# A change to a kernel

A Trainium2 kernel in Tile for eight cores. Each change is traced through the code before it is run; then its result is given, and at the end why.

## The inputs

From the reference program:

~~~python
kernel_name = 'mk_perceiver_d1_seqx_r8_755cec'
~~~

The reference program's inputs, by name, type and shape, before any split over the cores:

~~~text
x: bfloat16 [16, 64, 512]
ctx_4096: bfloat16 [16, 128, 512]
L0_xattn_Wq: bfloat16 [512, 4096]
L0_xattn_Wk: bfloat16 [512, 512]
L0_xattn_Wv: bfloat16 [512, 512]
L0_xattn_Wo: bfloat16 [4096, 512]
L0_attn_wq: bfloat16 [512, 512]
L0_attn_wk: bfloat16 [512, 512]
L0_attn_wv: bfloat16 [512, 512]
L0_attn_wo: bfloat16 [512, 512]
L0_ffn_router_weight: bfloat16 [64, 512]
L0_ffn_router_bias: bfloat16 [64]
L0_ffn_expert_bias: bfloat16 [64, 512]
~~~

## The kernel

This version passes the check below.

~~~python
import numpy as np
import ml_dtypes
import concourse.bass as bass
from concourse import mybir
from concourse.kernels.custom_comms.mesh import tile_mesh_allgather_device
BF = mybir.dt.bfloat16
F32 = mybir.dt.float32
ALU = mybir.AluOpType
ACTF = mybir.ActivationFunctionType
AX = mybir.AxisListType
NEG = -1.0e30
def input_shard_spec():
    return {
        "x": (("core_a", "core_b", "hbm"), None, None),
        "ctx_4096": (("core_a", "core_b", "hbm"), None, None),
    }
def _tables():
    inv = 1.0 / 10000.0 ** (np.arange(0, 16, 2).astype(np.float32) / 16)
    p = np.arange(128)
    t = np.arange(128) % 64
    f = inv[(p % 16) // 2][:, None] * t[None, :].astype(np.float32)
    cos = np.cos(f)
    sin = np.sin(f) * np.where(p % 2 == 0, -1.0, 1.0)[:, None]
    perm = np.zeros((128, 128), np.float32)
    perm[p, p ^ 1] = 1.0
    hm = (p[:, None] // 16 == np.arange(8)[None, :]).astype(np.float32)
    ident = np.eye(128, dtype=np.float32)
    q = np.arange(128) % 64
    k = np.arange(512) % 64
    cmask = np.where(k[None, :] <= q[:, None], 0.0, NEG)
    return np.concatenate([ident, perm, cos, sin, hm, cmask], 1).astype(ml_dtypes.bfloat16)
def kernel(tc, ins, outs):
    nc = tc.nc
    cb_d = nc.inline_tensor(_tables(), name="cbt")
    V, S, T, G = nc.vector, nc.scalar, nc.tensor, nc.gpsimd
    S.preload_act_table_set("natural_log_exp_and_others")
    with (
        tc.sbuf_pool(name="w", bufs=1) as wp,
        tc.sbuf_pool(name="wk", bufs=2) as kp,
        tc.sbuf_pool(name="st", bufs=4) as sp,
        tc.psum_pool(name="psy", bufs=1) as py,
    ):
        x = wp.tile([128, 512], BF, name="x")
        ctx = wp.tile([128, 2, 512], BF, name="ctx")
        idt = wp.tile([128, 128], BF, name="idt")
        cb = wp.tile([128, 904], BF, name="cb")
        wk = wp.tile([128, 4, 512], BF, name="wk")
        wv = wp.tile([128, 4, 512], BF, name="wv")
        wq = [[wp.tile([128, 4, 512], BF, name=f"wq{g}_{i}") for i in range(2)] for g in range(4)]
        wo = [[wp.tile([128, 4, 512], BF, name=f"wo{g}_{i}") for i in range(2)] for g in range(4)]
        wqr = ins["L0_xattn_Wq"].rearrange("(c p) n -> p c n", p=128)
        wor = ins["L0_xattn_Wo"].rearrange("(c p) n -> p c n", p=128)
        r4 = lambda n: ins[n].rearrange("(c p) n -> p c n", p=128)
        ld = nc.sync.dma_start
        ld(out=x[:], in_=ins["x"].rearrange("b s d -> (b s) d"))
        ld(out=idt[:], in_=cb_d[:, 0:128])
        ld(out=ctx[:], in_=ins["ctx_4096"].rearrange("b k d -> k b d"))
        ld(out=wv[:], in_=r4("L0_xattn_Wv"))
        ld(out=wk[:], in_=r4("L0_xattn_Wk"))
        for g in range(4):
            for i in range(2):
                o = g * 1024 + i * 512
                ld(out=wq[g][i][:], in_=wqr[:, :, o:o + 512])
        def ld_wo(g):
            for i in range(2):
                o = g * 8 + i * 4
                ld(out=wo[g][i][:], in_=wor[:, o:o + 4, :])
        ld_wo(0)
        ld_wo(1)
        aw = {}
        for n in ("wk", "wq"):
            aw[n] = wp.tile([128, 4, 512], BF, name="a" + n)
            ld(out=aw[n][:], in_=r4("L0_attn_" + n))
        ld_wo(2)
        ld_wo(3)
        rw = wp.tile([64, 512], BF, name="rw")
        rbB = wp.tile([128, 64], BF, name="rbB")
        eb = wp.tile([64, 512], BF, name="eb")
        ld(out=cb[:], in_=cb_d[:, 128:1032])
        ld(out=rw[:], in_=ins["L0_ffn_router_weight"][:, :])
        for n in ("wv", "wo"):
            aw[n] = wp.tile([128, 4, 512], BF, name="a" + n)
            ld(out=aw[n][:], in_=r4("L0_attn_" + n))
        ld(out=eb[:], in_=ins["L0_ffn_expert_bias"][:, :])
        ld(out=rbB[:], in_=ins["L0_ffn_router_bias"][:].unsqueeze(0).to_broadcast([128, 64]))
        ident = idt[:]
        perm = cb[:, 0:128]
        cosT = cb[:, 128:256]
        sinT = cb[:, 256:384]
        hm = cb[:, 384:392]
        cmask = cb[:, 392:904]
        epsc = wp.tile([128, 1], F32, name="epsc")
        V.memset(epsc[:], 1e-5)
        onep = wp.tile([128, 128], BF, name="onep")
        onem = wp.tile([128, 128], BF, name="onem")
        V.memset(onep[:], 1.0 / 512)
        V.memset(onem[:], -1.0 / 512)
        BUFS = {"a": 2, "s": 3, "pt": 1, "ot": 1, "m": 2, "t": 2, "z": 3}
        cur = [None]
        def bank(tag, shape, dt=F32, bufs=None):
            bufs = BUFS[tag]
            return cur[0].tile(shape, dt, tag=tag, name=tag, bufs=bufs)
        def ln_stats(src):
            st = sp.tile([128, 6], F32, name="bst")
            mv = sp.tile([128, 2], F32, name="mv")
            V.bn_stats(out=st[:], in_=src)
            V.bn_aggr(out=mv[:], in_=st[:])
            rstd = sp.tile([128, 1], F32, name="rstd")
            S.activation(rstd[:], mv[:, 1:2], ACTF.Ln, bias=epsc[:])
            S.activation(rstd[:], rstd[:], ACTF.Exp, scale=-0.5)
            return mv, rstd
        def ln_apply(out, src, mv, rstd):
            V.tensor_scalar(out, src, mv[:, 0:1], rstd[:], op0=ALU.subtract, op1=ALU.mult)
        def transpose4(dst_fn, src, tag="a"):
            pt = bank(tag, [128, 4, 128], BF)
            for c in range(4):
                T.transpose(pt[:, c, :], src[:, c * 128:(c + 1) * 128], ident)
            dst_fn(pt)
        NP = 6
        pbuf = [[wp.tile([128, 256], BF, name=f"pb{b}_{i}") for i in range(NP)] for b in range(2)]
        for i in range(NP):
            G.memset(pbuf[0][i][:, 192:256], 0.0)
            G.memset(pbuf[1][i][:, 0:64], 0.0)
        hsT = wp.tile([128, 4, 384], BF, name="hsT")
        xn = wp.tile([128, 512], BF, name="xn")
        vs = wp.tile([128, 3, 512], BF, name="vs")
        kt = wp.tile([128, 4, 384], BF, name="kt")
        y = py.tile([128, 4, 128], F32, name="y")
        sc = 1.0 / np.sqrt(128.0)
        qts, otss, pbs, ptsd = {}, {}, {}, {}
        pcount = [0, 0]
        def A(g, i):
            if i == 0:
                qts[g] = kp.tile([128, 2, 8, 64], BF, name="qt")
            ps = bank("a", [128, 4, 2, 64], bufs=1)
            for h in range(4):
                for c in range(4):
                    T.matmul(ps[:, h, :, :], wq[g][i][:, c, h * 128:(h + 1) * 128],
                             hsT[:, c, 128:256], start=(c == 0), stop=(c == 3))
            S.activation(qts[g][:, :, i * 4:(i + 1) * 4, :], ps[:].rearrange("p h b s -> p b h s"), ACTF.Copy, scale=sc)
        def B(u):
            g, b = divmod(u, 2)
            lo = 0 if b == 0 else 64
            pbs[u] = []
            for half in range(2):
                ss = bank("s", [128, 2, 192], bufs=4)
                for j in range(2):
                    hp = half * 2 + j
                    T.matmul(ss[:, j, :], qts[g][:, b, 2 * hp:2 * hp + 2, :], kt[:, g, b * 192:(b + 1) * 192], start=True, stop=True)
                nm = sp.tile([128, 2], F32, name="nm")
                V.tensor_reduce(nm[:], ss[:], axis=AX.X, op=ALU.max, negate=True)
                sm = sp.tile([128, 2], F32, name="sm")
                for j in range(2):
                    pb = pbuf[b][pcount[b] % NP]
                    pcount[b] += 1
                    pbs[u].append(pb)
                    S.activation(pb[:, lo:lo + 192], ss[:, j, :], ACTF.Exp, bias=nm[:, j:j + 1], scale=1.0,
                                 accum_out=sm[:, j:j + 1])
                rs = sp.tile([128, 2], F32, name="rs")
                V.reciprocal(rs[:], sm[:])
                for j in range(2):
                    pb = pbs[u][half * 2 + j]
                    V.tensor_scalar(pb[:, lo:lo + 192], pb[:, lo:lo + 192], rs[:, j:j + 1], None, op0=ALU.mult)
        def C(u):
            pt = bank("pt", [128, 2, 4, 128], BF, bufs=1)
            for hp in range(4):
                for blk in range(2):
                    T.transpose(pt[:, blk, hp, :], pbs[u][hp][:, blk * 128:(blk + 1) * 128], ident)
            ptsd[u] = kp.tile([128, 2, 512], BF, name="pts")
            V.tensor_copy(ptsd[u][:], pt[:].rearrange("p k j q -> p k (j q)"))
        def D(u):
            g, b = divmod(u, 2)
            if b == 0:
                otss[g] = kp.tile([128, 8, 2, 64], BF, name="ots")
            ot = bank("ot", [128, 8, 64], bufs=1)
            vi = (0, 1) if b == 0 else (1, 2)
            for blk in range(2):
                T.matmul(ot[:].rearrange("p h s -> p (h s)"), vs[:, vi[blk], g * 128:(g + 1) * 128], ptsd[u][:, blk, :],
                         start=(blk == 0), stop=(blk == 1))
            S.copy(otss[g][:, :, b, :], ot[:])
        def E0():
            for j in range(4):
                T.matmul(y[:, j, :], x[:, j * 128:(j + 1) * 128], ident, start=(j == 0), stop=False, skip_group_check=True)
        def E(g, i, js=range(4)):
            for j in js:
                for h in range(4):
                    T.matmul(y[:, j, :], wo[g][i][:, h, j * 128:(j + 1) * 128], otss[g][:, i * 4 + h, :, :], start=False,
                             stop=(g == 3 and i == 1 and h == 3), skip_group_check=True)
        with tc.psum_pool(name="psa", bufs=1) as pa, tc.manual_schedule(engines={mybir.EngineType.PE}):
            cur[0] = pa
            transpose4(lambda pt: V.tensor_copy(hsT[:, :, 0:128], pt[:]), ctx[:, 0, :], "s")
            transpose4(lambda pt: S.copy(hsT[:, :, 256:384], pt[:]), ctx[:, 1, :], "s")
            mv, rstd = ln_stats(x[:])
            ln_apply(xn[:], x[:], mv, rstd)
            transpose4(lambda pt: V.tensor_copy(hsT[:, :, 128:256], pt[:]), xn[:], "s")
            def VV(t):
                ps = bank("s", [128, 512])
                for c in range(4):
                    T.matmul(ps[:], hsT[:, c, t * 128:(t + 1) * 128], wv[:, c, :], start=(c == 0), stop=(c == 3))
                V.tensor_copy(vs[:, t, :], ps[:])
            VV(0)
            VV(2)
            VV(1)
            for g in range(4):
                ps = bank("s", [128, 512])
                for c in range(4):
                    T.matmul(ps[:, 0:384], wk[:, c, g * 128:(g + 1) * 128], hsT[:, c, :], start=(c == 0), stop=(c == 3))
                S.copy(kt[:, g, :], ps[:, 0:384])
            A(0, 0)
            A(0, 1)
            E0()
            for u in range(8):
                g, b = divmod(u, 2)
                B(u)
                if u >= 1:
                    C(u - 1)
                if g < 3:
                    A(g + 1, b)
                if u >= 3 and u < 6:
                    E((u - 3) // 2, (u - 3) % 2)
                if u == 7:
                    E(1, 1)
                if u >= 1:
                    D(u - 1)
            E(2, 0)
            C(7)
            E(2, 1)
            D(7)
            for j in range(4):
                E(3, 0, [j])
                E(3, 1, [j])
        vbd = wp.tile([128, 2, 16, 34], BF, name="vbd")
        G.memset(vbd[:], 0.0)
        G.memset(vbd[0:64, :, :, 32:33], 1.0)
        G.memset(vbd[64:128, :, :, 33:34], 1.0)
        wsum = {}
        for n in ("wk", "wq"):
            h0 = kp.tile([128, 512], F32, name="h0")
            h1 = kp.tile([128, 512], F32, name="h1")
            wsum[n] = wp.tile([128, 512], BF, name="ws" + n)
            G.tensor_tensor(h0[:], aw[n][:, 0, :], aw[n][:, 1, :], op=ALU.add)
            G.tensor_tensor(h1[:], aw[n][:, 2, :], aw[n][:, 3, :], op=ALU.add)
            G.tensor_tensor(wsum[n][:], h0[:], h1[:], op=ALU.add)
        BUFS.update({"kq": 2, "pm": 1, "s": 2, "pt": 1, "po": 1})
        with tc.psum_pool(name="psb", bufs=1, reuse_waits="tile") as pb_, tc.manual_schedule(engines={mybir.EngineType.PE}):
            cur[0] = pb_
            rst = sp.tile([64, 6], F32, name="rst")
            rmv = sp.tile([64, 2], F32, name="rmv")
            V.bn_stats(out=rst[:], in_=rw[:])
            V.bn_aggr(out=rmv[:], in_=rst[:])
            rwc = wp.tile([64, 512], BF, name="rwc")
            V.tensor_scalar(rwc[:], rw[:], rmv[:, 0:1], None, op0=ALU.subtract)
            rwT = wp.tile([128, 4, 64], BF, name="rwT")
            xT = wp.tile([128, 4, 128], BF, name="xT")
            sq = wp.tile([128, 4, 128], BF, name="sq")
            for j in range(4):
                if j % 2 == 0:
                    V.tensor_copy(xT[:, j, :], y[:, j, :])
                else:
                    S.copy(xT[:, j, :], y[:, j, :])
                V.tensor_tensor(sq[:, j, :], xT[:, j, :], xT[:, j, :], op=ALU.mult)
            kq = [bank("kq", [128, 2, 2, 128]) for _ in range(2)]
            def KQ(c, js, first=False, last=False):
                for i, n in enumerate(("wk", "wq")):
                    for j in js:
                        T.matmul(kq[c // 2][:, c % 2, i, :], aw[n][:, j, c * 128:(c + 1) * 128], xT[:, j, :],
                                 start=(j == 0 and i == 0 and c % 2 == 0), stop=False, skip_group_check=True)
            def KQm(c):
                for i, n in enumerate(("wk", "wq")):
                    T.matmul(kq[c // 2][:, c % 2, i, :], wsum[n][:, c * 128:(c + 1) * 128], nmB[:],
                             start=False, stop=True, skip_group_check=True)
            KQ(0, (0, 1, 2))
            KQ(1, (0, 1, 2))
            st = bank("pm", [128, 2, 128])
            for j in range(4):
                T.matmul(st[:, 0, :], onem[:], xT[:, j, :], start=(j == 0), stop=(j == 3))
            for j in range(4):
                T.matmul(st[:, 1, :], onep[:], sq[:, j, :], start=(j == 0), stop=(j == 3))
            nmB = wp.tile([128, 128], BF, name="nmB")
            S.copy(nmB[:], st[:, 0, :])
            msq = wp.tile([128, 128], F32, name="msq")
            V.tensor_tensor(msq[:], nmB[:], nmB[:], op=ALU.mult)
            var = wp.tile([128, 128], F32, name="var")
            V.tensor_tensor(var[:], st[:, 1, :], msq[:], op=ALU.subtract)
            V.tensor_scalar(var[:], var[:], 0.0, None, op0=ALU.max)
            S.activation(var[:], var[:], ACTF.Ln, bias=epsc[:])
            rsB = wp.tile([128, 128], BF, name="rsB")
            S.activation(rsB[:], var[:], ACTF.Exp, scale=-0.5)
            cosB = wp.tile([128, 128], BF, name="cosB")
            sinB = wp.tile([128, 128], BF, name="sinB")
            V.tensor_tensor(cosB[:], cosT, rsB[:], op=ALU.mult)
            V.tensor_tensor(sinB[:], sinT, rsB[:], op=ALU.mult)
            xs = wp.tile([128, 4, 128], BF, name="xs")
            b4 = lambda a: a.unsqueeze(1).to_broadcast([128, 4, 128])
            G.tensor_tensor(xs[:], xT[:], b4(nmB[:]), op=ALU.add)
            G.tensor_tensor(xs[:], xs[:], b4(rsB[:]), op=ALU.mult)
            KQ(0, (3,))
            KQ(1, (3,))
            KQ(2, range(4))
            KQ(3, range(4))
            rot = wp.tile([128, 4, 2, 128], BF, name="rot")
            ke = wp.tile([128, 4, 2, 8, 64], BF, name="ke")
            raws = [None] * 4
            b2 = lambda a: a.unsqueeze(1).to_broadcast([128, 2, 128])
            def evac_raw(c):
                raws[c] = kp.tile([128, 2, 128], BF, name="raw", bufs=4)
                S.copy(raws[c][:], kq[c // 2][:, c % 2])
            def perm_rope(c):
                pp = bank("pm", [128, 2, 128])
                T.matmul(pp[:].rearrange("p a t -> p (a t)"), perm, raws[c][:].rearrange("p a t -> p (a t)"), start=True, stop=True)
                t1 = kp.tile([128, 2, 128], BF, name="t1")
                t2 = kp.tile([128, 2, 128], BF, name="t2")
                V.tensor_tensor(t1[:], raws[c][:], b2(cosB[:]), op=ALU.mult)
                V.tensor_tensor(t2[:], pp[:], b2(sinB[:]), op=ALU.mult)
                V.tensor_tensor(rot[:, c], t1[:], t2[:], op=ALU.add)
                for b in range(2):
                    G.tensor_tensor(ke[:, c, b], rot[:, c, 0, b * 64:(b + 1) * 64].unsqueeze(1).to_broadcast([128, 8, 64]),
                                    hm.unsqueeze(2).to_broadcast([128, 8, 64]), op=ALU.mult)
            ss, ps_, on = {}, {}, {}
            onT = wp.tile([128, 4, 128], BF, name="onT")
            def M(c):
                ss[c] = bank("s", [128, 8, 64])
                T.matmul(ss[c][:].rearrange("p h k -> p (h k)"), ident, cmask, start=True, stop=False, skip_group_check=True)
            def SC(c):
                for b in range(2):
                    T.matmul(ss[c][b * 64:(b + 1) * 64].rearrange("p h k -> p (h k)"), rot[:, c, 1, b * 64:(b + 1) * 64],
                             ke[:, c, b].rearrange("p h k -> p (h k)"), start=False, stop=False, skip_group_check=True)
            def N(c):
                nm = sp.tile([128, 8], BF, name="nm8")
                V.tensor_reduce(nm[:], ss[c][:], axis=AX.X, op=ALU.max, negate=True)
                T.matmul(ss[c][:], ident, nm[:].unsqueeze(2).to_broadcast([128, 8, 64]), start=False, stop=True, skip_group_check=True)
                p = kp.tile([128, 4, 128], BF, name="p")
                S.activation(p[:].rearrange("p c k -> p (c k)"), ss[c][:].rearrange("p h k -> p (h k)"), ACTF.Exp, scale=0.25)
                ps_[c] = p
            def TP(c):
                pt = bank("pt", [128, 4, 128], BF)
                for r in range(4):
                    T.transpose(pt[:, r, :], ps_[c][:, r, :], ident)
                pT = kp.tile([128, 4, 128], BF, name="pT")
                S.copy(pT[:], pt[:])
                ps_[c] = pT
            def PV(c):
                po = bank("po", [128, 4, 34])
                for r in range(4):
                    for b in range(2):
                        T.matmul(po[b * 64:(b + 1) * 64, r, :], ps_[c][:, r, b * 64:(b + 1) * 64], vbd[:, b, c * 4 + r, :],
                                 start=True, stop=True)
                rs = sp.tile([128, 4, 2], F32, name="rs8")
                V.reciprocal(rs[:], po[:, :, 32:34])
                on[c] = kp.tile([128, 4, 2, 16], BF, name="on")
                V.tensor_tensor(on[c][:], po[:, :, 0:32].rearrange("p c (t d) -> p c t d", t=2),
                                rs[:].unsqueeze(3).to_broadcast([128, 4, 2, 16]), op=ALU.mult)
            def OT(c):
                pt2 = bank("pt", [128, 128], BF)
                T.transpose(pt2[:], on[c][:].rearrange("p c t d -> p (c t d)"), ident)
                V.tensor_copy(onT[:, c, :], pt2[:])
            def R0():
                T.matmul(y[:].rearrange("p j t -> p (j t)"), ident, xT[:].rearrange("p j t -> p (j t)"), start=True, stop=False,
                         skip_group_check=True)
                for j in range(4):
                    T.matmul(x2[:, j * 128:(j + 1) * 128], xT[:, j, :], ident, start=(j == 0), stop=False, skip_group_check=True)
            def W(c):
                T.matmul(x2[:], onT[:, c, :], aw["wo"][:, c, :], start=False, stop=(c == 3), skip_group_check=True)
                for j in range(4):
                    T.matmul(y[:, j, :], aw["wo"][:, c, j * 128:(j + 1) * 128], onT[:, c, :], start=False, stop=(c == 3),
                             skip_group_check=True)
            def VV2():
                ps = bank("kq", [128, 512])
                for j in range(4):
                    T.matmul(ps[:], xs[:, j, :], aw["wv"][:, j, :], start=(j == 0), stop=(j == 3))
                pv = ps[:].rearrange("p (j t d) -> p j t d", t=2, d=16)
                for b in range(2):
                    for t in range(2):
                        S.copy(vbd[t * 64:(t + 1) * 64, b, :, t * 16:(t + 1) * 16], pv[b * 64:(b + 1) * 64, :, t, :])
            for c in range(4):
                KQm(c)
                evac_raw(c)
            pr = bank("pt", [128, 4, 64], BF)
            for c in range(4):
                T.transpose(pr[:, c, :], rwc[:, c * 128:(c + 1) * 128], ident[0:64, 0:64])
            S.copy(rwT[:], pr[:])
            perm_rope(0)
            M(0)
            perm_rope(1)
            M(1)
            SC(0)
            perm_rope(2)
            VV2()
            N(0)
            SC(1)
            perm_rope(3)
            x2 = bank("kq", [128, 512])
            R0()
            N(1)
            TP(0)
            M(2)
            SC(2)
            PV(0)
            TP(1)
            N(2)
            M(3)
            SC(3)
            OT(0)
            PV(1)
            W(0)
            N(3)
            TP(2)
            OT(1)
            PV(2)
            W(1)
            TP(3)
            OT(2)
            PV(3)
            W(2)
            OT(3)
            W(3)
            st6 = sp.tile([128, 6], F32, name="bst")
            mv = sp.tile([128, 2], F32, name="mv")
            V.bn_stats(out=st6[:], in_=x2[:])
            V.bn_aggr(out=mv[:], in_=st6[:])
            rstd = sp.tile([128, 1], F32, name="rstd")
            S.activation(rstd[:], mv[:, 1:2], ACTF.Ln, bias=epsc[:])
            S.activation(rstd[:], rstd[:], ACTF.Exp, scale=-0.5)
            x2T = wp.tile([128, 4, 128], BF, name="x2T")
            for j in range(4):
                S.copy(x2T[:, j, :], y[:, j, :])
            lg = bank("s", [128, 64])
            for j in range(4):
                T.matmul(lg[:], x2T[:, j, :], rwT[:, j, :], start=(j == 0), stop=(j == 3))
            lgn = wp.tile([128, 64], F32, name="lgn")
            V.scalar_tensor_tensor(lgn[:], lg[:], rstd[:], rbB[:], op0=ALU.mult, op1=ALU.add)
            m8 = sp.tile([128, 8], F32, name="m8")
            V.max(out=m8[:], in_=lgn[:])
            nm = sp.tile([128, 1], F32, name="nmr")
            V.tensor_scalar(nm[:], m8[:, 0:1], -1.0, None, op0=ALU.mult)
            e = wp.tile([128, 64], F32, name="e")
            se = sp.tile([128, 1], F32, name="se")
            S.activation(e[:], lgn[:], ACTF.Exp, bias=nm[:], accum_out=se[:])
            rep = wp.tile([128, 64], F32, name="rep")
            V.match_replace(out=rep[:], in_to_replace=m8[:], in_values=lgn[:], imm_value=-3.0e38)
            wd = wp.tile([128, 64], BF, name="wd")
            ws = sp.tile([128, 1], F32, name="ws")
            V.scalar_tensor_tensor(wd[:], rep[:], -3.0e38, e[:], op0=ALU.is_equal, op1=ALU.mult, accum_out=ws[:])
            pw = bank("pt", [64, 128], BF)
            T.transpose(pw[:], wd[:], ident)
            wdT = wp.tile([64, 128], BF, name="wdT")
            V.tensor_copy(wdT[:], pw[:])
            rse = sp.tile([128, 1], F32, name="rse")
            V.reciprocal(rse[:], se[:])
            a = sp.tile([128, 1], F32, name="a")
            V.scalar_tensor_tensor(a[:], ws[:], rse[:], rstd[:], op0=ALU.mult, op1=ALU.mult)
            bb = sp.tile([128, 1], F32, name="bb")
            V.scalar_tensor_tensor(bb[:], mv[:, 0:1], -1.0, a[:], op0=ALU.mult, op1=ALU.mult)
            a1 = sp.tile([128, 1], F32, name="a1")
            V.tensor_scalar(a1[:], a[:], 1.0, None, op0=ALU.add)
            t = wp.tile([128, 512], F32, name="t")
            S.activation(t[:], x2[:], ACTF.Identity, scale=a1[:], bias=bb[:])
            pm = bank("po", [128, 512])
            T.matmul(pm[:], wdT[:], eb[:], start=True, stop=True)
            fin = wp.tile([128, 512], BF, name="fin")
            V.scalar_tensor_tensor(fin[:], pm[:], rse[:], t[:], op0=ALU.mult, op1=ALU.add)
        every = wp.tile([128, 8, 512], BF, name="every")
        tile_mesh_allgather_device(tc, every[:], fin[:], "R p f -> S p R f", replica_groups=[list(range(8))])
        nc.sync.dma_start(out=outs[0].rearrange("(r b) s d -> (b s) r d", r=8), in_=every[:])
~~~

## The check

Each version is built for the chip and then run in the instruction-level simulator with its race detector on. The run must end, and the outputs must be finite and agree with the reference within bounds. A version can fail by a data race, a semaphore race, a deadlock, NaN or inf, wrong values, a read of memory that it has not written, or a refusal by the build. The simulator fills memory that was never written with NaN and refuses most reads of bytes that still belong to an earlier tile. Tile gives a tile its slot at its first write; tiles of one tag take their slots in the order in which the code first writes them, while other ready work may be reordered; a deadlock over slots is found when the kernel is built.

## Change 1, to the kernel above

~~~diff
--- before.py
+++ after.py
@@ -23,12 +23,12 @@
     sin = np.sin(f) * np.where(p % 2 == 0, -1.0, 1.0)[:, None]
     perm = np.zeros((128, 128), np.float32)
     perm[p, p ^ 1] = 1.0
-    hm = (p[:, None] // 16 == np.arange(8)[None, :]).astype(np.float32)
+    opar = np.concatenate([np.tile((p // 16) % 2 == t, (128, 1)) for t in range(2)], 1).astype(np.float32)
     ident = np.eye(128, dtype=np.float32)
     q = np.arange(128) % 64
     k = np.arange(512) % 64
     cmask = np.where(k[None, :] <= q[:, None], 0.0, NEG)
-    return np.concatenate([ident, perm, cos, sin, hm, cmask], 1).astype(ml_dtypes.bfloat16)
+    return np.concatenate([ident, perm, cos, sin, opar, cmask], 1).astype(ml_dtypes.bfloat16)
 def kernel(tc, ins, outs):
     nc = tc.nc
     cb_d = nc.inline_tensor(_tables(), name="cbt")
@@ -43,7 +43,7 @@
         x = wp.tile([128, 512], BF, name="x")
         ctx = wp.tile([128, 2, 512], BF, name="ctx")
         idt = wp.tile([128, 128], BF, name="idt")
-        cb = wp.tile([128, 904], BF, name="cb")
+        cb = wp.tile([128, 1152], BF, name="cb")
         wk = wp.tile([128, 4, 512], BF, name="wk")
         wv = wp.tile([128, 4, 512], BF, name="wv")
         wq = [[wp.tile([128, 4, 512], BF, name=f"wq{g}_{i}") for i in range(2)] for g in range(4)]
@@ -76,26 +76,27 @@
         rw = wp.tile([64, 512], BF, name="rw")
         rbB = wp.tile([128, 64], BF, name="rbB")
         eb = wp.tile([64, 512], BF, name="eb")
-        ld(out=cb[:], in_=cb_d[:, 128:1032])
+        ld(out=cb[:], in_=cb_d[:, 128:1280])
         ld(out=rw[:], in_=ins["L0_ffn_router_weight"][:, :])
         for n in ("wv", "wo"):
             aw[n] = wp.tile([128, 4, 512], BF, name="a" + n)
-            ld(out=aw[n][:], in_=r4("L0_attn_" + n))
+        ld(out=aw["wv"][:], in_=r4("L0_attn_wv"))
+        for c in range(4):
+            ld(out=aw["wo"][c * 32:(c + 1) * 32, :, :],
+               in_=ins["L0_attn_wo"][c * 128:(c + 1) * 128, :].rearrange("(r q) n -> q r n", q=32))
         ld(out=eb[:], in_=ins["L0_ffn_expert_bias"][:, :])
         ld(out=rbB[:], in_=ins["L0_ffn_router_bias"][:].unsqueeze(0).to_broadcast([128, 64]))
         ident = idt[:]
         perm = cb[:, 0:128]
         cosT = cb[:, 128:256]
         sinT = cb[:, 256:384]
-        hm = cb[:, 384:392]
-        cmask = cb[:, 392:904]
+        opar = cb[:, 384:640]
+        cmask = cb[:, 640:1152]
         epsc = wp.tile([128, 1], F32, name="epsc")
         V.memset(epsc[:], 1e-5)
-        onep = wp.tile([128, 128], BF, name="onep")
         onem = wp.tile([128, 128], BF, name="onem")
-        V.memset(onep[:], 1.0 / 512)
         V.memset(onem[:], -1.0 / 512)
-        BUFS = {"a": 2, "s": 3, "pt": 1, "ot": 1, "m": 2, "t": 2, "z": 3}
+        BUFS = {"a": 2, "s": 2, "pt": 1, "ot": 1, "m": 2, "t": 2, "z": 3}
         cur = [None]
         def bank(tag, shape, dt=F32, bufs=None):
             bufs = BUFS[tag]
@@ -125,7 +126,8 @@
         xn = wp.tile([128, 512], BF, name="xn")
         vs = wp.tile([128, 3, 512], BF, name="vs")
         kt = wp.tile([128, 4, 384], BF, name="kt")
-        y = py.tile([128, 4, 128], F32, name="y")
+        ys = [py.tile([128, 4, 128], F32, name=f"y{i}") for i in range(2)]
+        yj = lambda j: ys[j // 2][:, j % 2, :]
         sc = 1.0 / np.sqrt(128.0)
         qts, otss, pbs, ptsd = {}, {}, {}, {}
         pcount = [0, 0]
@@ -143,7 +145,7 @@
             lo = 0 if b == 0 else 64
             pbs[u] = []
             for half in range(2):
-                ss = bank("s", [128, 2, 192], bufs=4)
+                ss = bank("s", [128, 2, 192])
                 for j in range(2):
                     hp = half * 2 + j
                     T.matmul(ss[:, j, :], qts[g][:, b, 2 * hp:2 * hp + 2, :], kt[:, g, b * 192:(b + 1) * 192], start=True, stop=True)
@@ -180,11 +182,11 @@
             S.copy(otss[g][:, :, b, :], ot[:])
         def E0():
             for j in range(4):
-                T.matmul(y[:, j, :], x[:, j * 128:(j + 1) * 128], ident, start=(j == 0), stop=False, skip_group_check=True)
+                T.matmul(yj(j), x[:, j * 128:(j + 1) * 128], ident, start=(j % 2 == 0), stop=False, skip_group_check=True)
         def E(g, i, js=range(4)):
             for j in js:
                 for h in range(4):
-                    T.matmul(y[:, j, :], wo[g][i][:, h, j * 128:(j + 1) * 128], otss[g][:, i * 4 + h, :, :], start=False,
+                    T.matmul(yj(j), wo[g][i][:, h, j * 128:(j + 1) * 128], otss[g][:, i * 4 + h, :, :], start=False,
                              stop=(g == 3 and i == 1 and h == 3), skip_group_check=True)
         with tc.psum_pool(name="psa", bufs=1) as pa, tc.manual_schedule(engines={mybir.EngineType.PE}):
             cur[0] = pa
@@ -226,22 +228,24 @@
             C(7)
             E(2, 1)
             D(7)
-            for j in range(4):
-                E(3, 0, [j])
-                E(3, 1, [j])
-        vbd = wp.tile([128, 2, 16, 34], BF, name="vbd")
+            for js in ((0, 1), (2, 3)):
+                E(3, 0, js)
+                E(3, 1, js)
+        vbd = wp.tile([128, 2, 16, 32], BF, name="vbd")
         G.memset(vbd[:], 0.0)
-        G.memset(vbd[0:64, :, :, 32:33], 1.0)
-        G.memset(vbd[64:128, :, :, 33:34], 1.0)
+        onesbd = wp.tile([128, 32], BF, name="onesbd")
+        G.memset(onesbd[:], 0.0)
+        G.memset(onesbd[0:64, 0:16], 1.0)
+        G.memset(onesbd[64:128, 16:32], 1.0)
         wsum = {}
-        for n in ("wk", "wq"):
+        for n in ("wk", "wq", "wv"):
             h0 = kp.tile([128, 512], F32, name="h0")
             h1 = kp.tile([128, 512], F32, name="h1")
             wsum[n] = wp.tile([128, 512], BF, name="ws" + n)
             G.tensor_tensor(h0[:], aw[n][:, 0, :], aw[n][:, 1, :], op=ALU.add)
             G.tensor_tensor(h1[:], aw[n][:, 2, :], aw[n][:, 3, :], op=ALU.add)
             G.tensor_tensor(wsum[n][:], h0[:], h1[:], op=ALU.add)
-        BUFS.update({"kq": 2, "pm": 1, "s": 2, "pt": 1, "po": 1})
+        BUFS.update({"kq": 2, "pm": 1, "s": 3})
         with tc.psum_pool(name="psb", bufs=1, reuse_waits="tile") as pb_, tc.manual_schedule(engines={mybir.EngineType.PE}):
             cur[0] = pb_
             rst = sp.tile([64, 6], F32, name="rst")
@@ -252,178 +256,159 @@
             V.tensor_scalar(rwc[:], rw[:], rmv[:, 0:1], None, op0=ALU.subtract)
             rwT = wp.tile([128, 4, 64], BF, name="rwT")
             xT = wp.tile([128, 4, 128], BF, name="xT")
-            sq = wp.tile([128, 4, 128], BF, name="sq")
+            for h in range(2):
+                S.copy(xT[:, 2 * h:2 * h + 2, :], ys[h][:, 0:2, :])
+            kq = {n: bank("kq", [128, 4, 128]) for n in ("wk", "wq")}
+            def KQ(n, cs, js):
+                for c in cs:
+                    for j in js:
+                        T.matmul(kq[n][:, c, :], aw[n][:, j, c * 128:(c + 1) * 128], xT[:, j, :],
+                                 start=(j == 0 and c == 0), stop=False, skip_group_check=True)
+            def KQm(n):
+                for c in range(4):
+                    T.matmul(kq[n][:, c, :], wsum[n][:, c * 128:(c + 1) * 128], nmB[:], start=False, stop=True, skip_group_check=True)
+            KQ("wk", range(4), (0, 1))
+            mb = bank("pm", [128, 128])
             for j in range(4):
-                if j % 2 == 0:
-                    V.tensor_copy(xT[:, j, :], y[:, j, :])
-                else:
-                    S.copy(xT[:, j, :], y[:, j, :])
-                V.tensor_tensor(sq[:, j, :], xT[:, j, :], xT[:, j, :], op=ALU.mult)
-            kq = [bank("kq", [128, 2, 2, 128]) for _ in range(2)]
-            def KQ(c, js, first=False, last=False):
-                for i, n in enumerate(("wk", "wq")):
-                    for j in js:
-                        T.matmul(kq[c // 2][:, c % 2, i, :], aw[n][:, j, c * 128:(c + 1) * 128], xT[:, j, :],
-                                 start=(j == 0 and i == 0 and c % 2 == 0), stop=False, skip_group_check=True)
-            def KQm(c):
-                for i, n in enumerate(("wk", "wq")):
-                    T.matmul(kq[c // 2][:, c % 2, i, :], wsum[n][:, c * 128:(c + 1) * 128], nmB[:],
-                             start=False, stop=True, skip_group_check=True)
-            KQ(0, (0, 1, 2))
-            KQ(1, (0, 1, 2))
-            st = bank("pm", [128, 2, 128])
+                T.matmul(mb[:], onem[:], xT[:, j, :], start=(j == 0), stop=(j == 3))
+            nmB = wp.tile([128, 128], BF, name="nmB")
+            S.copy(nmB[:], mb[:])
+            x2 = ys[0][:].rearrange("p j t -> p (j t)")
+            x2t = ys[1]
             for j in range(4):
-                T.matmul(st[:, 0, :], onem[:], xT[:, j, :], start=(j == 0), stop=(j == 3))
-            for j in range(4):
-                T.matmul(st[:, 1, :], onep[:], sq[:, j, :], start=(j == 0), stop=(j == 3))
-            nmB = wp.tile([128, 128], BF, name="nmB")
-            S.copy(nmB[:], st[:, 0, :])
-            msq = wp.tile([128, 128], F32, name="msq")
-            V.tensor_tensor(msq[:], nmB[:], nmB[:], op=ALU.mult)
-            var = wp.tile([128, 128], F32, name="var")
-            V.tensor_tensor(var[:], st[:, 1, :], msq[:], op=ALU.subtract)
-            V.tensor_scalar(var[:], var[:], 0.0, None, op0=ALU.max)
-            S.activation(var[:], var[:], ACTF.Ln, bias=epsc[:])
-            rsB = wp.tile([128, 128], BF, name="rsB")
-            S.activation(rsB[:], var[:], ACTF.Exp, scale=-0.5)
-            cosB = wp.tile([128, 128], BF, name="cosB")
-            sinB = wp.tile([128, 128], BF, name="sinB")
-            V.tensor_tensor(cosB[:], cosT, rsB[:], op=ALU.mult)
-            V.tensor_tensor(sinB[:], sinT, rsB[:], op=ALU.mult)
-            xs = wp.tile([128, 4, 128], BF, name="xs")
-            b4 = lambda a: a.unsqueeze(1).to_broadcast([128, 4, 128])
-            G.tensor_tensor(xs[:], xT[:], b4(nmB[:]), op=ALU.add)
-            G.tensor_tensor(xs[:], xs[:], b4(rsB[:]), op=ALU.mult)
-            KQ(0, (3,))
-            KQ(1, (3,))
-            KQ(2, range(4))
-            KQ(3, range(4))
-            rot = wp.tile([128, 4, 2, 128], BF, name="rot")
-            ke = wp.tile([128, 4, 2, 8, 64], BF, name="ke")
-            raws = [None] * 4
+                T.matmul(x2[:, j * 128:(j + 1) * 128], xT[:, j, :], ident, start=(j == 0), stop=False, skip_group_check=True)
+            mv, rstd = ln_stats(x2)
+            rs4 = sp.tile([128, 1], F32, name="rs4")
+            G.tensor_scalar(rs4[:], rstd[:], 0.25, None, op0=ALU.mult)
+            drs = wp.tile([128, 128], BF, name="drs")
+            V.tensor_scalar(drs[:], ident, rstd[:], None, op0=ALU.mult)
+            KQ("wk", range(4), (2, 3))
+            KQm("wk")
+            raw = {n: wp.tile([128, 4, 128], BF, name="raw" + n) for n in ("wk", "wq")}
+            rot = {n: wp.tile([128, 4, 128], BF, name="rot" + n) for n in ("wk", "wq")}
+            ke = wp.tile([128, 4, 2, 128], BF, name="ke")
+            rsP = wp.tile([128, 2, 128], BF, name="rsP")
             b2 = lambda a: a.unsqueeze(1).to_broadcast([128, 2, 128])
-            def evac_raw(c):
-                raws[c] = kp.tile([128, 2, 128], BF, name="raw", bufs=4)
-                S.copy(raws[c][:], kq[c // 2][:, c % 2])
-            def perm_rope(c):
-                pp = bank("pm", [128, 2, 128])
-                T.matmul(pp[:].rearrange("p a t -> p (a t)"), perm, raws[c][:].rearrange("p a t -> p (a t)"), start=True, stop=True)
+            def evac_raw(n):
+                for h in range(2):
+                    S.copy(raw[n][:, 2 * h:2 * h + 2, :], kq[n][:, 2 * h:2 * h + 2, :])
+            def perm_rope(n, h, pool, viaact):
+                sl = slice(2 * h, 2 * h + 2)
+                pp = bank("s", [128, 2, 128])
+                T.matmul(pp[:].rearrange("p a t -> p (a t)"), perm, raw[n][:, sl].rearrange("p a t -> p (a t)"), start=True, stop=True)
                 t1 = kp.tile([128, 2, 128], BF, name="t1")
                 t2 = kp.tile([128, 2, 128], BF, name="t2")
-                V.tensor_tensor(t1[:], raws[c][:], b2(cosB[:]), op=ALU.mult)
-                V.tensor_tensor(t2[:], pp[:], b2(sinB[:]), op=ALU.mult)
-                V.tensor_tensor(rot[:, c], t1[:], t2[:], op=ALU.add)
-                for b in range(2):
-                    G.tensor_tensor(ke[:, c, b], rot[:, c, 0, b * 64:(b + 1) * 64].unsqueeze(1).to_broadcast([128, 8, 64]),
-                                    hm.unsqueeze(2).to_broadcast([128, 8, 64]), op=ALU.mult)
-            ss, ps_, on = {}, {}, {}
-            onT = wp.tile([128, 4, 128], BF, name="onT")
-            def M(c):
-                ss[c] = bank("s", [128, 8, 64])
-                T.matmul(ss[c][:].rearrange("p h k -> p (h k)"), ident, cmask, start=True, stop=False, skip_group_check=True)
-            def SC(c):
-                for b in range(2):
-                    T.matmul(ss[c][b * 64:(b + 1) * 64].rearrange("p h k -> p (h k)"), rot[:, c, 1, b * 64:(b + 1) * 64],
-                             ke[:, c, b].rearrange("p h k -> p (h k)"), start=False, stop=False, skip_group_check=True)
-            def N(c):
-                nm = sp.tile([128, 8], BF, name="nm8")
-                V.tensor_reduce(nm[:], ss[c][:], axis=AX.X, op=ALU.max, negate=True)
-                T.matmul(ss[c][:], ident, nm[:].unsqueeze(2).to_broadcast([128, 8, 64]), start=False, stop=True, skip_group_check=True)
-                p = kp.tile([128, 4, 128], BF, name="p")
-                S.activation(p[:].rearrange("p c k -> p (c k)"), ss[c][:].rearrange("p h k -> p (h k)"), ACTF.Exp, scale=0.25)
-                ps_[c] = p
-            def TP(c):
-                pt = bank("pt", [128, 4, 128], BF)
-                for r in range(4):
-                    T.transpose(pt[:, r, :], ps_[c][:, r, :], ident)
-                pT = kp.tile([128, 4, 128], BF, name="pT")
-                S.copy(pT[:], pt[:])
-                ps_[c] = pT
-            def PV(c):
-                po = bank("po", [128, 4, 34])
-                for r in range(4):
-                    for b in range(2):
-                        T.matmul(po[b * 64:(b + 1) * 64, r, :], ps_[c][:, r, b * 64:(b + 1) * 64], vbd[:, b, c * 4 + r, :],
-                                 start=True, stop=True)
-                rs = sp.tile([128, 4, 2], F32, name="rs8")
-                V.reciprocal(rs[:], po[:, :, 32:34])
-                on[c] = kp.tile([128, 4, 2, 16], BF, name="on")
-                V.tensor_tensor(on[c][:], po[:, :, 0:32].rearrange("p c (t d) -> p c t d", t=2),
-                                rs[:].unsqueeze(3).to_broadcast([128, 4, 2, 16]), op=ALU.mult)
-            def OT(c):
-                pt2 = bank("pt", [128, 128], BF)
-                T.transpose(pt2[:], on[c][:].rearrange("p c t d -> p (c t d)"), ident)
-                V.tensor_copy(onT[:, c, :], pt2[:])
-            def R0():
-                T.matmul(y[:].rearrange("p j t -> p (j t)"), ident, xT[:].rearrange("p j t -> p (j t)"), start=True, stop=False,
-                         skip_group_check=True)
-                for j in range(4):
-                    T.matmul(x2[:, j * 128:(j + 1) * 128], xT[:, j, :], ident, start=(j == 0), stop=False, skip_group_check=True)
-            def W(c):
-                T.matmul(x2[:], onT[:, c, :], aw["wo"][:, c, :], start=False, stop=(c == 3), skip_group_check=True)
-                for j in range(4):
-                    T.matmul(y[:, j, :], aw["wo"][:, c, j * 128:(j + 1) * 128], onT[:, c, :], start=False, stop=(c == 3),
-                             skip_group_check=True)
-            def VV2():
-                ps = bank("kq", [128, 512])
-                for j in range(4):
-                    T.matmul(ps[:], xs[:, j, :], aw["wv"][:, j, :], start=(j == 0), stop=(j == 3))
-                pv = ps[:].rearrange("p (j t d) -> p j t d", t=2, d=16)
-                for b in range(2):
-                    for t in range(2):
-                        S.copy(vbd[t * 64:(t + 1) * 64, b, :, t * 16:(t + 1) * 16], pv[b * 64:(b + 1) * 64, :, t, :])
-            for c in range(4):
-                KQm(c)
-                evac_raw(c)
-            pr = bank("pt", [128, 4, 64], BF)
+                (G if pool else V).tensor_tensor(t1[:], raw[n][:, sl], b2(cosT), op=ALU.mult)
+                if viaact:
+                    sw = kp.tile([128, 2, 128], BF, name="sw")
+                    S.copy(sw[:], pp[:])
+                    V.tensor_tensor(t2[:], sw[:], b2(sinT), op=ALU.mult)
+                else:
+                    V.tensor_tensor(t2[:], pp[:], b2(sinT), op=ALU.mult)
+                V.tensor_tensor(rot[n][:, sl], t1[:], t2[:], op=ALU.add)
+            def keys(h):
+                sl = slice(2 * h, 2 * h + 2)
+                V.tensor_tensor(ke[:, sl], rot["wk"][:, sl].unsqueeze(2).to_broadcast([128, 2, 2, 128]),
+                                rsP[:].unsqueeze(1).to_broadcast([128, 2, 2, 128]), op=ALU.mult)
+            evac_raw("wk")
+            KQ("wq", (0, 1), range(4))
+            perm_rope("wk", 0, False, False)
+            KQ("wq", (2, 3), range(4))
+            KQm("wq")
+            evac_raw("wq")
+            perm_rope("wk", 1, False, True)
+            rp = bank("pm", [128, 2, 128])
+            for t in range(2):
+                T.matmul(rp[:, t, :], opar[:, t * 128:(t + 1) * 128], drs[:], start=True, stop=True)
+            S.copy(rsP[:], rp[:])
+            keys(0)
+            pv_ = bank("kq", [128, 512])
+            for j in range(4):
+                T.matmul(pv_[:], xT[:, j, :], aw["wv"][:, j, :], start=(j == 0), stop=False)
+            T.matmul(pv_[:], nmB[:], wsum["wv"][:], start=False, stop=True)
+            perm_rope("wq", 0, True, True)
+            keys(1)
+            perm_rope("wq", 1, True, True)
+            pv = pv_[:].rearrange("p (j t d) -> p j t d", t=2, d=16)
+            for b in range(2):
+                for t in range(2):
+                    S.activation(vbd[t * 64:(t + 1) * 64, b, :, t * 16:(t + 1) * 16], pv[b * 64:(b + 1) * 64, :, t, :],
+                                 ACTF.Copy, scale=rstd[b * 64:(b + 1) * 64, :])
+            pr = bank("pm", [128, 4, 64], BF)
             for c in range(4):
                 T.transpose(pr[:, c, :], rwc[:, c * 128:(c + 1) * 128], ident[0:64, 0:64])
             S.copy(rwT[:], pr[:])
-            perm_rope(0)
+            ss, ps_ = {}, {}
+            onT = wp.tile([128, 4, 128], BF, name="onT")
+            def M(r):
+                ss[r] = bank("s", [128, 8, 64])
+                T.matmul(ss[r][:].rearrange("p h k -> p (h k)"), ident, cmask, start=True, stop=False, skip_group_check=True)
+            def SC(r):
+                for c in range(4):
+                    for b in range(2):
+                        T.matmul(ss[r][b * 64:(b + 1) * 64, 2 * c:2 * c + 2, :], rot["wq"][32 * r:32 * r + 32, c, b * 64:(b + 1) * 64],
+                                 ke[32 * r:32 * r + 32, c, :, b * 64:(b + 1) * 64], start=False, stop=False, skip_group_check=True)
+            def N(r):
+                nm = sp.tile([128, 8], BF, name="nm8")
+                V.tensor_reduce(nm[:], ss[r][:], axis=AX.X, op=ALU.max, negate=True)
+                T.matmul(ss[r][:], ident, nm[:].unsqueeze(2).to_broadcast([128, 8, 64]), start=False, stop=True, skip_group_check=True)
+                p = kp.tile([128, 4, 128], BF, name="p")
+                S.activation(p[:].rearrange("p c k -> p (c k)"), ss[r][:].rearrange("p h k -> p (h k)"), ACTF.Exp, scale=rs4[:])
+                ps_[r] = p
+            def TP(r):
+                pt = bank("kq", [128, 4, 128], BF)
+                for c in range(4):
+                    T.transpose(pt[:, c, :], ps_[r][:, c, :], ident)
+                pT = kp.tile([128, 4, 128], BF, name="pT")
+                S.copy(pT[:], pt[:])
+                ps_[r] = pT
+            def PV(r):
+                po = bank("kq", [128, 2, 128])
+                for c in range(4):
+                    T.matmul(po[c * 32:(c + 1) * 32, 1, :], onesbd[:], ps_[r][:, c, :], start=True, stop=True)
+                    for b in range(2):
+                        T.matmul(po[c * 32:(c + 1) * 32, 0, b * 64:(b + 1) * 64], vbd[:, b, c * 4 + r, :],
+                                 ps_[r][:, c, b * 64:(b + 1) * 64], start=True, stop=True)
+                rs = kp.tile([128, 128], F32, name="rs8")
+                V.reciprocal(rs[:], po[:, 1, :])
+                V.tensor_tensor(onT[:, r, :], po[:, 0, :], rs[:], op=ALU.mult)
+            def R0():
+                T.matmul(x2t[:].rearrange("p j t -> p (j t)"), ident, xT[:].rearrange("p j t -> p (j t)"),
+                         start=True, stop=False, skip_group_check=True)
+            def W(r):
+                T.matmul(x2, onT[:, r, :], aw["wo"][:, r, :], start=False, stop=(r == 3), skip_group_check=True)
+                for j in range(4):
+                    T.matmul(x2t[:, j, :], aw["wo"][:, r, j * 128:(j + 1) * 128], onT[:, r, :], start=False, stop=(r == 3),
+                             skip_group_check=True)
             M(0)
-            perm_rope(1)
             M(1)
+            M(2)
             SC(0)
-            perm_rope(2)
-            VV2()
+            SC(1)
+            SC(2)
             N(0)
-            SC(1)
-            perm_rope(3)
-            x2 = bank("kq", [128, 512])
             R0()
+            M(3)
             N(1)
+            SC(3)
             TP(0)
-            M(2)
-            SC(2)
+            N(2)
             PV(0)
             TP(1)
-            N(2)
-            M(3)
-            SC(3)
-            OT(0)
+            N(3)
             PV(1)
             W(0)
-            N(3)
             TP(2)
-            OT(1)
             PV(2)
             W(1)
             TP(3)
-            OT(2)
+            W(2)
             PV(3)
-            W(2)
-            OT(3)
             W(3)
-            st6 = sp.tile([128, 6], F32, name="bst")
-            mv = sp.tile([128, 2], F32, name="mv")
-            V.bn_stats(out=st6[:], in_=x2[:])
-            V.bn_aggr(out=mv[:], in_=st6[:])
-            rstd = sp.tile([128, 1], F32, name="rstd")
-            S.activation(rstd[:], mv[:, 1:2], ACTF.Ln, bias=epsc[:])
-            S.activation(rstd[:], rstd[:], ACTF.Exp, scale=-0.5)
+            mv, rstd = ln_stats(x2)
             x2T = wp.tile([128, 4, 128], BF, name="x2T")
-            for j in range(4):
-                S.copy(x2T[:, j, :], y[:, j, :])
+            for h in range(2):
+                S.copy(x2T[:, 2 * h:2 * h + 2, :], x2t[:, 2 * h:2 * h + 2, :])
             lg = bank("s", [128, 64])
             for j in range(4):
                 T.matmul(lg[:], x2T[:, j, :], rwT[:, j, :], start=(j == 0), stop=(j == 3))
@@ -438,27 +423,26 @@
             S.activation(e[:], lgn[:], ACTF.Exp, bias=nm[:], accum_out=se[:])
             rep = wp.tile([128, 64], F32, name="rep")
             V.match_replace(out=rep[:], in_to_replace=m8[:], in_values=lgn[:], imm_value=-3.0e38)
+            nb = sp.tile([128, 1], F32, name="nb")
+            V.scalar_tensor_tensor(nb[:], mv[:, 0:1], -1.0, rstd[:], op0=ALU.mult, op1=ALU.mult)
+            xc = wp.tile([128, 512], BF, name="xc")
+            S.activation(xc[:], x2, ACTF.Identity, scale=rstd[:], bias=nb[:])
             wd = wp.tile([128, 64], BF, name="wd")
             ws = sp.tile([128, 1], F32, name="ws")
             V.scalar_tensor_tensor(wd[:], rep[:], -3.0e38, e[:], op0=ALU.is_equal, op1=ALU.mult, accum_out=ws[:])
-            pw = bank("pt", [64, 128], BF)
-            T.transpose(pw[:], wd[:], ident)
+            rse = sp.tile([128, 1], F32, name="rse")
+            V.reciprocal(rse[:], se[:])
+            dse = wp.tile([128, 128], BF, name="dse")
+            V.tensor_scalar(dse[:], ident, rse[:], None, op0=ALU.mult)
+            pw = bank("pm", [64, 128])
+            T.matmul(pw[:], wd[:], dse[:], start=True, stop=True)
             wdT = wp.tile([64, 128], BF, name="wdT")
             V.tensor_copy(wdT[:], pw[:])
-            rse = sp.tile([128, 1], F32, name="rse")
-            V.reciprocal(rse[:], se[:])
-            a = sp.tile([128, 1], F32, name="a")
-            V.scalar_tensor_tensor(a[:], ws[:], rse[:], rstd[:], op0=ALU.mult, op1=ALU.mult)
-            bb = sp.tile([128, 1], F32, name="bb")
-            V.scalar_tensor_tensor(bb[:], mv[:, 0:1], -1.0, a[:], op0=ALU.mult, op1=ALU.mult)
-            a1 = sp.tile([128, 1], F32, name="a1")
-            V.tensor_scalar(a1[:], a[:], 1.0, None, op0=ALU.add)
-            t = wp.tile([128, 512], F32, name="t")
-            S.activation(t[:], x2[:], ACTF.Identity, scale=a1[:], bias=bb[:])
-            pm = bank("po", [128, 512])
-            T.matmul(pm[:], wdT[:], eb[:], start=True, stop=True)
+            wsn = sp.tile([128, 1], F32, name="wsn")
+            V.tensor_tensor(wsn[:], ws[:], rse[:], op=ALU.mult)
+            T.matmul(x2, wdT[:], eb[:], start=False, stop=True, skip_group_check=True)
             fin = wp.tile([128, 512], BF, name="fin")
-            V.scalar_tensor_tensor(fin[:], pm[:], rse[:], t[:], op0=ALU.mult, op1=ALU.add)
+            V.scalar_tensor_tensor(fin[:], xc[:], wsn[:], x2, op0=ALU.mult, op1=ALU.add)
         every = wp.tile([128, 8, 512], BF, name="every")
         tile_mesh_allgather_device(tc, every[:], fin[:], "R p f -> S p R f", replica_groups=[list(range(8))])
         nc.sync.dma_start(out=outs[0].rearrange("(r b) s d -> (b s) r d", r=8), in_=every[:])
~~~

### Trace

1. Hunks in order.
   - The table swaps `hm` for `opar` (256 columns), and `cb` becomes 1152 wide.
   - `aw["wo"]` is loaded in four 32-partition pieces. `onep` goes.
   - `"s"` becomes 2 in the first PSUM pool. `y` becomes `ys[0]`, `ys[1]`, addressed by `yj`.
   - The last `E` calls are grouped by pairs of j. `vbd` loses its ones columns to `onesbd`. `wsum["wv"]` is added.
   - The second pool uses `kq` 2, `pm` 1, `s` 3. The self-attention is rewritten by row group r.
   - The tail folds the expert product into `x2`.

2. Table widths. ident 128, perm 128, cos 128, sin 128, opar 256 and cmask 512 give 1280. `cb_d[:, 128:1280]` is 1152 columns; `cmask = cb[:, 640:1152]` is 512 wide and `opar` is 256. The comprehension's `t` does not disturb the outer `t`, which has already been used. Each opar half is [128,128], with column m equal to (m//16)%2==t. The widths agree.

3. PSUM banks. `ys` are two tiles of 4·128·4 = 2048 bytes, so two banks. The first pool has a 2, s 2, pt 1, ot 1 = 6, since `bank` overrides its argument with `BUFS[tag]`. The second has 2+1+3 = 6. Each phase totals 8, the number the Trainium skill gives. It fits exactly.

4. Can two `s` slots lock up the first pool? `B(u)` first writes two `s` tiles. Its half 0 needs the half-0 tile of `B(u-1)` released, which needs that unit's exps and so free `pbuf` entries. With NP=6 and four per unit, u=2 takes entries 4,5,0,1, freed by `C(0)`, issued in trip 1. u=7 (b=1, fourth use) takes entries 0..3: 0 and 1 were last used by u=3, 2 and 3 by u=5, and `C(5)` is issued in trip 6. Every release stands earlier in PE order, so there is no cycle.

5. Accumulation in `ys`. `E0` uses `start=(j % 2 == 0)`: j=0 clears bank ys[0], j=1 overwrites on clear bits, j=2 clears ys[1], j=3 overwrites. `E` then adds. Columns 2 and 3 stay unwritten, and `S.copy(xT[:, 2 * h:2 * h + 2, :], ys[h][:, 0:2, :])` reads only 0 and 1. Later `x2` (ys[0]) is rewritten with `start=(j == 0)` for all four j before `ln_stats(x2)`; R0 starts ys[1] over its full width. Tile orders these writes after the copies because the views belong to the same tiles. No unwritten column is read.

6. `KQ("wk", range(4), (0, 1))`: c=0,j=0 starts; c=1,j=0 finds clear bits and overwrites; c=3,j=1 adds; then j=2,3 and `KQm` add. `wq` starts at c=0,j=0 in its other bank. `nmB` is -mean in every partition, so wsumᵀ·nmB subtracts mean times the column sum. `pv_` uses nmB as lhsT and `wsum["wv"]` as rhs, giving [token, channel]. The G loop writes `wsum["wv"]` from `aw["wv"]`, whose load is issued earlier. The sums are right.

7. Scaling by rstd. rp[m,t,tok] = Σk opar[k,m]·drs[k,tok] = parity(m)·rstd(tok), because drs is diagonal. `keys` multiplies rot by it, so keys carry rstd and the head mask within a 32-row group. Queries stay raw, and exp uses `scale=rs4[:]`, that is 0.25·rstd of the query on the partition; it is positive, so the raw maximum remains the maximum. The causal diagonal is unmasked, so the sum is near 1 or more. The `keys` operands have three free dimensions of 2,2,128. They match in shape, all in SBUF.

8. `SC(r)`: lhsT is rot[32r:32r+32, c, 64 tokens] and rhs is ke on the same partitions, [32,2,64]; the output is [64,2,64]. For r=3 the start is 96, an allowed tile position. Could different row tiles write one bank at once, which the Trainium skill says raises a collision? SC(0), SC(1), SC(2) run together but write ss[0], ss[1], ss[2], separate banks. Within SC(r) every matmul is row tile r. M(r) before it uses all rows and so includes tile r; N's matmul waits for the V reduction. SC(3) writes the bank that ss[0] had, but only once ss[0] is free, so no two distinct 32-row tiles meet in a bank at once.

9. `PV(r)`: p is [token, c, (t k)], so pT chunk c has rows (t k). vbd[:, b, 4c+r, :] has rows (t k) and columns (t d), so the output is [32,64] at partition 32c. onesbd puts the sum of head t into its 16 rows. Each quadrant sees three starts, clearing bits only; nothing adds later in that group, so the data stands. All use full rows and different column tiles, which may share a bank. The quotient gives onT[32c+(t d), r, token], channel 128c+32r+16t+d. The `wo` load puts row c·128+r·32+q at partition 32c+q, index r. The layouts match.

10. Slots in the second pool. `kq` order: wk, wq, pv_, then TP0, PV0, TP1, PV1, TP2, PV2, TP3, PV3. pv_ needs wk evacuated; TP0 needs wq evacuated; PV0 needs pv_ read by the four activations; TP1 needs pT0 copied. All readers precede. `s`: four pp, M0, M1, M2, M3, lg. M3 needs ss[0] free, and N(0) is ahead of M(3) on PE. lg is last. `pm`: mb, rp, pr, pw, each read before the next. `p` with two slots: N(2) follows TP(0), N(3) follows TP(1). `pT`: TP(2) follows PV(0), TP(3) follows PV(1). `rstd` in sp has three allocations against four slots. No deadlock appears.

11. Operand legality. G's new work (`rs4`, t1 for the queries, memsets) touches SBUF only. V ops with PSUM have one PSUM tensor each: t2 with pp, onT with po, fin with x2. `S.activation(vbd[...], pv[...], ACTF.Copy, scale=rstd[b * 64:(b + 1) * 64, :])` passes a pointer scale; input and scale start at the same partition, and the Trainium skill says scale may be a per-partition pointer. It also says Copy has its own operand handling without saying what it refuses. The output's move to t*64 is a 64-partition shift between starts 0 and 64. This is the least certain operand.

12. Tail. pw = wdᵀ·diag(rse) is [64,128]. `T.matmul(x2, wdT[:], eb[:], start=False, ...)` adds to ys[0], whose bits are set by the `x2` group and never cleared since; R0's start hits ys[1] only. xc and the statistics read x2 in code before that write, so Tile orders them. fin = xc·wsn + x2 equals x2 + ws·rse·(x2−mean)·rstd plus the scaled expert sum, the same expression as before. K=64 here follows full-row writes long completed, since wdT depends on x2 through ln_stats.

13. Leftover names: `hm`, `onep`, `y`, tags `pt` and `po` have no use left in the second phase. `vbd` zeros come from the whole memset before the four activations.

14. Weighing. No fault was found. The riskiest new access is row-tiled `SC`, closed by `ss[r] = bank("s", [128, 8, 64])`, which gives SC(0), SC(1) and SC(2) separate banks and SC(3) the bank of ss[0] only once that is free; the pointer scale on Copy leaves a small chance of a refusal. The forecast is that the version should pass.

Verdict before the run: it passes the check (chance of passing: 79 in 100).

### Result

The version passed the check.

## Why change 1 passed

A near version was refused by the build:

~~~text
ValueError: Not enough space for pool "psb" with 14 kb per partition, max_allocated=0 in MemoryType.PSUM. There was 6 banks left
Pool allocated at kernel.py:280
~~~

From that version to this one (the hunks that bear on the fault; 3 others are left out):

~~~diff
--- before.py
+++ after.py
@@ -127,5 +127,5 @@
         vs = wp.tile([128, 3, 512], BF, name="vs")
         kt = wp.tile([128, 4, 384], BF, name="kt")
-        ys = [py.tile([128, 2, 128], F32, name=f"y{i}") for i in range(2)]
+        ys = [py.tile([128, 4, 128], F32, name=f"y{i}") for i in range(2)]
         yj = lambda j: ys[j // 2][:, j % 2, :]
         sc = 1.0 / np.sqrt(128.0)
@@ -246,5 +246,5 @@
             G.tensor_tensor(h1[:], aw[n][:, 2, :], aw[n][:, 3, :], op=ALU.add)
             G.tensor_tensor(wsum[n][:], h0[:], h1[:], op=ALU.add)
-        BUFS.update({"kq": 2, "pm": 1, "s": 3, "x2": 1})
+        BUFS.update({"kq": 2, "pm": 1, "s": 3})
         with tc.psum_pool(name="psb", bufs=1, reuse_waits="tile") as pb_, tc.manual_schedule(engines={mybir.EngineType.PE}):
             cur[0] = pb_
@@ -258,5 +258,5 @@
             xT = wp.tile([128, 4, 128], BF, name="xT")
             for h in range(2):
-                S.copy(xT[:, 2 * h:2 * h + 2, :], ys[h][:])
+                S.copy(xT[:, 2 * h:2 * h + 2, :], ys[h][:, 0:2, :])
             kq = {n: bank("kq", [128, 4, 128]) for n in ("wk", "wq")}
             def KQ(n, cs, js):
@@ -274,8 +274,9 @@
             nmB = wp.tile([128, 128], BF, name="nmB")
             S.copy(nmB[:], mb[:])
-            x2 = bank("x2", [128, 512])
+            x2 = ys[0][:].rearrange("p j t -> p (j t)")
+            x2t = ys[1]
             for j in range(4):
                 T.matmul(x2[:, j * 128:(j + 1) * 128], xT[:, j, :], ident, start=(j == 0), stop=False, skip_group_check=True)
-            mv, rstd = ln_stats(x2[:])
+            mv, rstd = ln_stats(x2)
             rs4 = sp.tile([128, 1], F32, name="rs4")
             G.tensor_scalar(rs4[:], rstd[:], 0.25, None, op0=ALU.mult)
@@ -373,11 +374,10 @@
                 V.tensor_tensor(onT[:, r, :], po[:, 0, :], rs[:], op=ALU.mult)
             def R0():
-                for h in range(2):
-                    T.matmul(ys[h][:].rearrange("p j t -> p (j t)"), ident, xT[:, 2 * h:2 * h + 2].rearrange("p j t -> p (j t)"),
-                             start=True, stop=False, skip_group_check=True)
+                T.matmul(x2t[:].rearrange("p j t -> p (j t)"), ident, xT[:].rearrange("p j t -> p (j t)"),
+                         start=True, stop=False, skip_group_check=True)
             def W(r):
-                T.matmul(x2[:], onT[:, r, :], aw["wo"][:, r, :], start=False, stop=(r == 3), skip_group_check=True)
+                T.matmul(x2, onT[:, r, :], aw["wo"][:, r, :], start=False, stop=(r == 3), skip_group_check=True)
                 for j in range(4):
-                    T.matmul(yj(j), aw["wo"][:, r, j * 128:(j + 1) * 128], onT[:, r, :], start=False, stop=(r == 3),
+                    T.matmul(x2t[:, j, :], aw["wo"][:, r, j * 128:(j + 1) * 128], onT[:, r, :], start=False, stop=(r == 3),
                              skip_group_check=True)
             M(0)
~~~

The place where this could most easily have broken is the PSUM budget of the second phase. `BUFS.update({"kq": 2, "pm": 1, "s": 3})` asks for six banks, and `ys` in the outer pool holds two for the whole kernel, which makes the eight banks per partition that the PSUM skill page gives.

The near version also had `"x2": 1`, so its second pool asked for seven banks. Its message says so: 14 kb at 2 KiB a bank is seven, and "6 banks left" is eight less the two `ys` tiles. Those tiles were `[128, 2, 128]` F32, 1024 bytes, yet each took a whole bank, because PSUM tiles are padded to one.

The lines that keep this version right are `x2 = ys[0][:].rearrange("p j t -> p (j t)")` and `x2t = ys[1]`. Widening `ys` to 2048 bytes costs no bank, and `x2` needs none of its own. The reuse is sound because `S.copy(xT[:, 2 * h:2 * h + 2, :], ys[h][:, 0:2, :])` reads the old sums first; the transposed-back matmuls into `x2` need `xT`, and `start=(j == 0)` reopens the bank.

The trace in hindsight. The forecast was right. Step 3 decided it: two banks for `ys` plus six in each phase is eight, and the near version's refusal at seven confirms the limit. Step 5 covers the reuse of the two `ys` banks.

Step 4 can be recounted at "u=7 (b=1, fourth use) takes entries 0..3: 0 and 1 were last used by u=3, 2 and 3 by u=5". For b=1, u=1 takes 0,1,2,3, u=3 takes 4,5,0,1, u=5 takes 2,3,4,5, so u=7 does take 0..3 with those last users; that count holds.

The pass settles the doubt of step 11 for the build and simulator: `ACTF.Copy` with the pointer scale `rstd[b * 64:(b + 1) * 64, :]` was accepted. A chip was not run.

To carry over. When a change adds or moves PSUM accumulators, count whole banks over all pools open at once, since a half-bank tile costs a full one. Where an old accumulator is reused, check that its last reader precedes the matmul that restarts it.
